# A change to a kernel

A Trainium2 kernel in Tile for eight cores. Each change is traced through the code before it is run; then its result is given, and at the end why.

## The inputs

From the reference program:

~~~python
kernel_name = 'mk_conv_seq_d1_conv_nchw512_5f3a53'
_drawn_inputs = setup_float32
def setup_float32(seed: int = 0):
    np.random.seed(seed)
    _w = jnp.asarray
    def _rec_inputs():
        import jax
        import jax.numpy as jnp
        _gk = jax.random.key(0)
        x = 7.22e-05 + 1 * jax.random.normal(jax.random.fold_in(_gk, 1), (16, 512, 32, 32), jnp.float32)
        return x
    x = _rec_inputs()
    def _L0_conv_setup():
        import jax, jax.numpy as jnp
        import numpy as np
        import math
        GROUPS = 32
        EPS = 1e-05
        NUM_HEADS = 8
        def group_norm(x, gamma, beta):
            B, C, T = x.shape
            xg = x.reshape(B, GROUPS, C // GROUPS, T)
            mean = xg.mean(axis=(2, 3), keepdims=True)
            var = xg.var(axis=(2, 3), keepdims=True)
            xn = (xg - mean) * jax.lax.rsqrt(var + EPS)
            return xn.reshape(B, C, T) * gamma[None, :, None] + beta[None, :, None]
        def qkv_attention(qkv, num_heads):
            B, C3, T = qkv.shape
            split = C3 // (3 * num_heads)
            q, k, v = jnp.split(qkv, 3, axis=1)
            scale = 1.0 / math.sqrt(math.sqrt(split))
            q = (q * scale).reshape(B * num_heads, split, T)
            k = (k * scale).reshape(B * num_heads, split, T)
            v = v.reshape(B * num_heads, split, T)
            w = jnp.einsum('bct,bcs->bts', q, k)
            w = jax.nn.softmax(w.astype(jnp.float32), axis=-1).astype(w.dtype)
            out = jnp.einsum('bts,bcs->bct', w, v)
            return out.reshape(B, -1, T)
        key = jax.random.key(0)
        ks = jax.random.split(key, 6)
        B, C, H, W = (16, 512, 32, 32)
        x = jax.random.normal(ks[0], (B, C, H, W), dtype=jnp.float32)
        gamma = jnp.ones((C,), jnp.float32)
        beta = jnp.zeros((C,), jnp.float32)
        w_qkv = jax.random.normal(ks[1], (3 * C, C), jnp.float32) * (1.0 / math.sqrt(C))
        b_qkv = jax.random.normal(ks[2], (3 * C,), jnp.float32) * 0.01
        w_proj = jax.random.normal(ks[3], (C, C), jnp.float32) * (1.0 / math.sqrt(C))
        b_proj = jax.random.normal(ks[4], (C,), jnp.float32) * 0.01
        return {'x': x, 'gamma': gamma, 'beta': beta, 'w_qkv': w_qkv, 'b_qkv': b_qkv, 'w_proj': w_proj, 'b_proj': b_proj}
    _L0_conv_all = _L0_conv_setup()
    _L0_conv_in = {k: v for k, v in _L0_conv_all.items() if k in ('gamma', 'beta', 'w_qkv', 'b_qkv', 'w_proj', 'b_proj', )}
    del _L0_conv_all
    return {
        "x": x,
        "L0_conv_gamma": _L0_conv_in["gamma"],
        "L0_conv_beta": _L0_conv_in["beta"],
        "L0_conv_w_qkv": _L0_conv_in["w_qkv"],
        "L0_conv_b_qkv": _L0_conv_in["b_qkv"],
        "L0_conv_w_proj": _L0_conv_in["w_proj"],
        "L0_conv_b_proj": _L0_conv_in["b_proj"],
    }
def setup_float32(seed=0):
    import zlib
    import numpy as np
    out = dict(_drawn_inputs(seed))
    spreads = {'L0_conv_gamma': (1.0, 0.2), 'L0_conv_beta': (0.0, 0.1)}
    factors = {'L0_conv_b_qkv': 5.983, 'L0_conv_b_proj': 6.11}
    for name, (base, spread) in spreads.items():
        noise = np.random.default_rng([zlib.crc32(name.encode()), seed]).standard_normal(out[name].shape)
        drawn = base * np.exp(spread * noise) if base else spread * noise
        out[name] = jnp.asarray(drawn.astype(out[name].dtype))
    for name, factor in factors.items():
        out[name] = (out[name] * factor).astype(out[name].dtype)
    return out
def setup_inputs():
    return {k: jnp.asarray(v).astype(jnp.bfloat16) for k, v in setup_float32(0).items()}
~~~

## The kernel

This version passes the check below.

~~~python
import concourse.bass as bass
from concourse import mybir
from concourse.libnrt import (
    PhysicalAddress,
    get_dma_mask_from_physical,
    logical_to_physical_core_id,
)
F32 = mybir.dt.float32
BF = mybir.dt.bfloat16
AF = mybir.ActivationFunctionType
ALU = mybir.AluOpType
ENG = mybir.EngineType
NCORES = 8
EPS = 1e-5
def input_shard_spec():
    return {}
def _rank0_route(arm):
    me = arm.logical % NCORES
    p0 = logical_to_physical_core_id(arm.logical - me, arm.node_id_4)
    return me, p0, PhysicalAddress.from_phys(p0).pnc
def _arrivals(arm, p0):
    total = 0
    for r in range(1, NCORES):
        src = logical_to_physical_core_id(arm.logical + r, arm.node_id_4)
        total += bin(get_dma_mask_from_physical(src, p0)).count("1")
    return total
def kernel(tc, ins, outs):
    nc = tc.nc
    x = ins["x"]
    gamma, beta = ins["L0_conv_gamma"], ins["L0_conv_beta"]
    w_qkv, b_qkv = ins["L0_conv_w_qkv"], ins["L0_conv_b_qkv"]
    w_proj, b_proj = ins["L0_conv_w_proj"], ins["L0_conv_b_proj"]
    out = outs[0]
    xv = x[:, :, :, :].rearrange("b (ct p) h w -> b ct p (h w)", p=128)
    outv = out[:, :, :, :].rearrange("bb (ot p) h w -> bb p ot (h w)", p=128)
    recv0 = nc.dram_tensor("recv_0", [8, 128, 4, 512], BF)
    recv1 = nc.dram_tensor("recv_1", [8, 128, 4, 512], BF)
    recv3 = nc.dram_tensor("recv_3", [8, 128, 4, 512], BF)
    with (
        tc.sbuf_pool(name="cst", bufs=1) as cst,
        tc.sbuf_pool(name="work", bufs=2) as work,
        tc.psum_pool(name="ps", bufs=2) as ps,
    ):
        recv2 = cst.tile([128, 4, 8, 512], BF, name="recv2")
        cc = tc.collective(
            replica_groups=[list(range(NCORES))],
            shared_outs=[recv0[:], recv1[:], recv3[:], recv2[:]],
            sems=7,
        )
        with cc as cc:
            body(tc, nc, cc, cst, work, ps, xv, outv, gamma, beta, w_qkv, b_qkv,
                 w_proj, b_proj, (recv0, recv1, recv3), recv2)
def body(tc, nc, cc, cst, work, ps, xv, outv, gamma, beta, w_qkv, b_qkv,
         w_proj, b_proj, rdram, recv2):
    ident = cst.tile([128, 128], BF, name="ident")
    nc.gpsimd.memset(ident[:], 0.0)
    nc.gpsimd.affine_select(
        out=ident[:], in_=ident[:], compare_op=ALU.not_equal, fill=1.0, base=0,
        pattern=[[-1, 128]], channel_multiplier=1)
    gmat = cst.tile([128, 8, 16], F32, name="gmat")
    nc.gpsimd.memset(gmat[:], 1.0 / 16.0)
    nc.gpsimd.affine_select(
        out=gmat[:], in_=gmat[:], compare_op=ALU.is_ge, fill=0.0, base=0,
        pattern=[[-16, 8], [0, 16]], channel_multiplier=1)
    nc.gpsimd.affine_select(
        out=gmat[:], in_=gmat[:], compare_op=ALU.is_ge, fill=0.0, base=15,
        pattern=[[16, 8], [0, 16]], channel_multiplier=-1)
    xn = [cst.tile([128, 4, 1024], BF, name=f"xn{b}") for b in range(2)]
    wnat = cst.tile([128, 16, 512], BF, name="wnat")
    prow = cst.tile([24, 128], BF, name="prow")
    par = cst.tile([128, 24], F32, name="par")
    parb = cst.tile([128, 24], BF, name="parb")
    wqkv_v = w_qkv[:, :].rearrange("(ot p) c -> p ot c", p=128)
    wproj_v = w_proj[:, :].rearrange("(ot p) c -> p ot c", p=128)
    nhalf = cst.tile([128, 4], F32, name="nhalf")
    nc.gpsimd.memset(nhalf[:], -0.5)
    pids = {nc.sync: nc.sync.partition_id(), nc.scalar: nc.scalar.partition_id()}
    def load_x(b, ct, eng):
        eng.dma_start(out=xn[b][:, ct, :], in_=xv[bass.ds(pids[eng] * 2 + b, 1), ct, :, :].rearrange("o p f -> (o p) f"))
    def load_w(o0, o1, eng):
        src = wqkv_v[:, o0:o1, :] if o1 <= 12 else wproj_v[:, o0 - 12:o1 - 12, :]
        eng.dma_start(out=wnat[:, o0:o1, :], in_=src)
    load_x(0, 0, nc.sync)
    load_x(0, 1, nc.scalar)
    load_x(0, 2, nc.sync)
    load_w(0, 1, nc.scalar)
    load_x(0, 3, nc.sync)
    load_w(4, 5, nc.scalar)
    nc.sync.dma_start(out=prow[0:4, :], in_=gamma[:].rearrange("(k p) -> k p", p=128))
    nc.sync.dma_start(out=prow[4:8, :], in_=beta[:].rearrange("(k p) -> k p", p=128))
    nc.sync.dma_start(out=prow[8:20, :], in_=b_qkv[:].rearrange("(k p) -> k p", p=128))
    nc.sync.dma_start(out=prow[20:24, :], in_=b_proj[:].rearrange("(k p) -> k p", p=128))
    load_w(8, 12, nc.sync)
    load_w(1, 2, nc.sync)
    load_w(5, 6, nc.sync)
    load_w(2, 4, nc.sync)
    load_w(6, 8, nc.sync)
    for ct in range(4):
        load_x(1, ct, nc.sync)
    load_w(12, 16, nc.sync)
    wT = cst.tile([128, 4, 1536], BF, name="wT")
    wpT = cst.tile([128, 4, 512], BF, name="wpT")
    vT = [cst.tile([128, 8, 8, 65], BF, name=f"vT{b}") for b in range(2)]
    for b in range(2):
        nc.gpsimd.memset(vT[b][:, :, :, 64:65], 1.0)
    def mm_tile(shape=(128, 512), dt=F32):
        return ps.tile(list(shape), dt, name="f", bufs=2)
    def wtrans(ot, copy):
        pt = mm_tile((128, 4, 128), BF)
        for ct in range(4):
            nc.tensor.transpose(pt[:, ct, :], wnat[:, ot, ct * 128:(ct + 1) * 128], ident[:])
        dst = wT[:, :, ot * 128:(ot + 1) * 128] if ot < 12 else \
            wpT[:, :, (ot - 12) * 128:(ot - 11) * 128]
        copy(dst, pt[:])
    def act_copy(o, i):
        nc.scalar.copy(o, i)
    def dve_copy(o, i):
        nc.vector.tensor_copy(o, i)
    gst = {}
    def gn_alloc(b):
        gst[b] = dict(
            st=cst.tile([128, 4, 2, 6], F32, name=f"bnst{b}"),
            mv=cst.tile([128, 4, 2], F32, name=f"mv{b}"),
            sq=cst.tile([128, 4], F32, name=f"sq{b}"),
            g=cst.tile([128, 4, 2], F32, name=f"g{b}"),
            sa=cst.tile([128, 4], F32, name=f"sa{b}"),
            sb=cst.tile([128, 4], F32, name=f"sb{b}"),
        )
    def gn_stats(b, ct, halves=(0, 1)):
        t = gst[b]
        for h in halves:
            nc.vector.bn_stats(t["st"][:, ct, h, :], xn[b][:, ct, h * 512:(h + 1) * 512])
        if 1 in halves:
            nc.vector.bn_aggr(t["mv"][:, ct, :], t["st"][:, ct, :, :].rearrange("p a b -> p (a b)"))
    def gn_coef(b):
        t = gst[b]
        mv, sq, g, sa, sb = t["mv"], t["sq"], t["g"], t["sa"], t["sb"]
        nc.vector.tensor_tensor(sq[:], mv[:, :, 0], mv[:, :, 0], ALU.mult)
        nc.vector.tensor_tensor(mv[:, :, 1], mv[:, :, 1], sq[:], ALU.add)
        gp = ps.tile([128, 4, 2], F32, name="f", bufs=2)
        nc.tensor.matmul(gp[:].rearrange("p a b -> p (a b)"),
                         gmat[:].rearrange("p a b -> p (a b)"),
                         mv[:].rearrange("p a b -> p (a b)"), start=True, stop=True)
        nc.vector.tensor_copy(g[:], gp[:])
        nc.vector.tensor_tensor(sq[:], g[:, :, 0], g[:, :, 0], ALU.mult)
        nc.vector.scalar_tensor_tensor(sa[:], g[:, :, 1], EPS, sq[:], ALU.add, ALU.subtract)
        nc.gpsimd.tensor_tensor(sa[:], sa[:], nhalf[:], ALU.pow)
        nc.vector.tensor_tensor(sb[:], g[:, :, 0], par[:, 0:4], ALU.mult)
        nc.vector.tensor_tensor(sb[:], sb[:], sa[:], ALU.mult)
        nc.vector.tensor_tensor(sa[:], sa[:], par[:, 0:4], ALU.mult)
        nc.vector.tensor_tensor(sb[:], par[:, 4:8], sb[:], ALU.subtract)
    def gn_apply(eng, b, ct, sl):
        t = gst[b]
        eng.tensor_scalar(xn[b][:, ct, sl], xn[b][:, ct, sl],
                          t["sa"][:, ct:ct + 1], t["sb"][:, ct:ct + 1], ALU.mult, ALU.add)
    q_t, k_t = {}, {}
    def alloc_qk(b, p):
        q_t[b, p] = work.tile([128, 1024], BF, name=f"q{p}", bufs=1)
        k_t[b, p] = work.tile([128, 1024], BF, name=f"k{p}", bufs=1)
    def qk_chunk(b, p, which, half):
        def run():
            if (b, p) not in q_t:
                alloc_qk(b, p)
            dst = (q_t if which == 0 else k_t)[b, p]
            ot = which * 4 + p
            pt = mm_tile()
            for ct in range(4):
                nc.tensor.matmul(pt[:], wT[:, ct, ot * 128:(ot + 1) * 128],
                                 xn[b][:, ct, half * 512:(half + 1) * 512],
                                 start=ct == 0, stop=ct == 3)
            nc.vector.tensor_scalar(dst[:, half * 512:(half + 1) * 512], pt[:],
                                    par[:, 8 + ot:9 + ot], None, ALU.add)
        return (1052, run)
    def v_chunk(b, tt):
        def run():
            pt = mm_tile()
            for ct in range(4):
                nc.tensor.matmul(pt[:], xn[b][:, ct, tt * 128:(tt + 1) * 128],
                                 wT[:, ct, 1024:1536], start=ct == 0, stop=ct == 3)
            nc.vector.tensor_copy(vT[b][:, tt, :, 0:64],
                                  pt[:].rearrange("p (h d) -> p h d", h=8))
        return (1052, run)
    pT, hsb = {}, {}
    hT = {}
    stage = {(b, tb): cst.tile([128, 4, 512], BF, name=f"stage{b}{tb}")
             for b in range(2) for tb in range(2)}
    bpc = cst.tile([128, 4], F32, name="bpc")
    def qk_step(b, tb, p, s):
        if s == 0:
            pT[b, tb, p] = work.tile([128, 8, 2, 512], BF, name="pT", bufs=3)
        sp = ps.tile([128, 2, 512], F32, name="s", bufs=3)
        for h in range(2):
            nc.tensor.matmul(sp[:, h, :], k_t[b, p][64 * h:64 * h + 64, s * 128:(s + 1) * 128],
                             q_t[b, p][64 * h:64 * h + 64, tb * 512:(tb + 1) * 512],
                             start=True, stop=True)
        return lambda: nc.scalar.activation(pT[b, tb, p][:, s, :, :], sp[:], AF.Exp, scale=0.125)
    def av_item(b, tb, p, tt):
        def run():
            u = (b, tb, p)
            pt = ps.tile([128, 2, 65], F32, name="f", bufs=2)
            if tt == 0:
                hsb[u] = work.tile([128, 4, 2, 64], BF, name="hsb", bufs=2)
            for h in range(2):
                for s in range(8):
                    nc.tensor.matmul(pt[:, h, :], pT[u][:, s, h, tt * 128:(tt + 1) * 128],
                                     vT[b][:, s, 2 * p + h, :], start=s == 0, stop=s == 7)
            rc = work.tile([128, 2], F32, name="rc", bufs=4)
            nc.vector.reciprocal(rc[:], pt[:, :, 64])
            nc.vector.tensor_tensor(hsb[u][:, tt, :, :], pt[:, :, 0:64],
                                    rc[:].unsqueeze(2).to_broadcast([128, 2, 64]), ALU.mult)
        return (530, run)
    def tr_item(b, tb, p):
        def run():
            u = (b, tb, p)
            pt = mm_tile((128, 4, 128), BF)
            for tt in range(4):
                nc.tensor.transpose(pt[:, tt, :], hsb[u][:, tt, :, :].rearrange("p a b -> p (a b)"),
                                    ident[:])
            if (b, tb) not in hT:
                hT[b, tb] = work.tile([128, 4, 512], BF, name="hT", bufs=3)
            nc.vector.tensor_copy(hT[b, tb][:, p, :], pt[:].rearrange("p a b -> p (a b)"))
        return (270, run)
    def proj_mm(pt, b, tb, ot, p0, p1):
        for p in range(p0, p1):
            nc.tensor.matmul(pt, wpT[:, p, ot * 128:(ot + 1) * 128], hT[b, tb][:, p, :],
                             start=p == 0, stop=p == 3)
    def proj_out(pt, b, tb, ot):
        nc.vector.scalar_tensor_tensor(stage[b, tb][:, ot, :], pt, bpc[:, ot:ot + 1],
                                       xn[b][:, ot, tb * 512:(tb + 1) * 512], ALU.add, ALU.add)
    def proj_chunk(b, tb, ot):
        def run():
            pt = mm_tile()
            proj_mm(pt[:], b, tb, ot, 0, 4)
            proj_out(pt[:], b, tb, ot)
        return (1052, run)
    def send(piece):
        if piece < 3:
            b, tb = divmod(piece, 2)
            buf = rdram[piece]
            src = stage[b, tb][:]
            dst = lambda r: buf[r]
            osl = lambda r: outv[2 * r + b, :, :, tb * 512:(tb + 1) * 512]
            acq = buf[:]
        else:
            ot = piece - 3
            src = stage[1, 1][:, ot, :]
            dst = lambda r: recv2[:, ot, r, :]
            osl = lambda r: outv[2 * r + 1, :, ot, 512:1024]
            acq = recv2[:, ot, :, :]
        for arm in tc.SwitchCoreId([ENG.Pool, ENG.SP]):
            me, p0, pnc = _rank0_route(arm)
            if me:
                cc.remote_dma(dst(me), src, remote_sem=cc.sems[piece], pid=pnc,
                              routing_id=arm.pa.rid,
                              dma_engine_mask=get_dma_mask_from_physical(arm.pa.phys, p0))
            else:
                if piece == 0:
                    cc.wait_entry_barrier(synchronizes=[r[:] for r in rdram] + [recv2[:]])
                nc.sync.dma_start(out=osl(0), in_=src)
                cc.wait_inc(cc.sems[piece], _arrivals(arm, p0), acquire=[acq])
                for r in range(1, NCORES):
                    nc.sync.dma_start(out=osl(r), in_=dst(r))
    units = [(0, tb, p) for p in range(4) for tb in range(2)] + \
            [(1, tb, p) for tb in range(2) for p in range(4)]
    junk = cst.tile([128, 512], BF, name="junk")
    def warm(n):
        jp = ps.tile([128, 512], F32, name="s", bufs=3)
        for _ in range(n):
            nc.tensor.matmul(jp[:], junk[:, 0:128], junk[:], start=True, stop=True)
    with tc.manual_schedule(engines={ENG.PE, ENG.Activation, ENG.DVE}):
        nc.vector.memset(junk[:], 0.0)
        gn_alloc(0)
        gn_alloc(1)
        acs = cst.tile([128, 2], F32, name="acs")
        scr = cst.tile([128, 1024], BF, name="scr")
        warm(10)
        gn_stats(0, 0)
        nc.scalar.activation(scr[:], xn[0][:, 1, :], AF.Identity, scale=1.0 / 1024, accum_out=acs[:, 0:1])
        nc.scalar.activation(scr[:], xn[0][:, 1, :], AF.Square, scale=1.0 / 32, accum_out=acs[:, 1:2])
        gn_stats(0, 2)
        wtrans(0, act_copy)
        gn_stats(0, 3)
        mv0 = gst[0]["mv"]
        nc.vector.tensor_copy(mv0[:, 1, 0:1], acs[:, 0:1])
        nc.vector.tensor_tensor(acs[:, 0:1], acs[:, 0:1], acs[:, 0:1], ALU.mult)
        nc.vector.tensor_tensor(mv0[:, 1, 1:2], acs[:, 1:2], acs[:, 0:1], ALU.subtract)
        wtrans(4, act_copy)
        pp = ps.tile([128, 24], BF, name="f", bufs=2)
        nc.tensor.transpose(pp[:], prow[:], ident[0:24, 0:24])
        nc.vector.tensor_copy(par[:], pp[:])
        warm(4)
        gn_coef(0)
        nc.vector.tensor_copy(parb[:], pp[:])
        for ct in range(4):
            gn_apply(nc.vector, 0, ct, slice(0, 512))
        for ct in range(4):
            gn_apply(nc.vector, 0, ct, slice(512, 1024))
        for c in (qk_chunk(0, 0, 0, 0), qk_chunk(0, 0, 1, 0), qk_chunk(0, 0, 1, 1),
                  qk_chunk(0, 0, 0, 1)):
            c[1]()
        def qk4(b, p):
            return [qk_chunk(b, p, w, h) for w, h in ((1, 0), (1, 1), (0, 0), (0, 1))]
        def wt(ot):
            return (270, lambda: wtrans(ot, dve_copy))
        def free(fn, *a):
            return (1, lambda: fn(*a))
        def bias_item():
            def run():
                pt = mm_tile((128, 4))
                for ot in range(4):
                    for p in range(4):
                        nc.tensor.matmul(pt[:, ot:ot + 1], wpT[:, p, ot * 128:(ot + 1) * 128],
                                         parb[:, 16 + p:17 + p], start=p == 0, stop=p == 3)
                nc.vector.tensor_tensor(bpc[:], pt[:], par[:, 20:24], ALU.add)
            return (400, run)
        def sends(piece):
            return (1, lambda: send(piece))
        seq = [wt(8), wt(9), wt(10), wt(11)] + [v_chunk(0, tt) for tt in range(8)] + \
            [wt(5), wt(1)] + qk4(0, 1)
        n01 = len(seq)
        seq += [wt(6), wt(2)] + qk4(0, 2) + [wt(7), wt(3)] + qk4(0, 3)
        for ct in range(4):
            for h in range(2):
                seq.insert(n01 - 2 + 2 * (2 * ct + h), free(gn_stats, 1, ct, (h,)))
        seq += [free(gn_coef, 1)]
        seq += [free(lambda ct: gn_apply(nc.gpsimd, 1, ct, slice(0, 1024)), ct) for ct in range(4)]
        seq += qk4(1, 0) + [v_chunk(1, tt) for tt in range(8)] + qk4(1, 1) + \
            [wt(12), wt(13), wt(14), wt(15), bias_item()] + qk4(1, 2) + qk4(1, 3) + \
            [proj_chunk(0, 0, ot) for ot in range(4)] + [sends(0)] + \
            [proj_chunk(0, 1, ot) for ot in range(4)] + [sends(1)] + \
            [proj_chunk(1, 0, ot) for ot in range(4)] + [sends(2)]
        def cost(l):
            return sum(c for c, _ in l)
        early = 6000
        quota = [7200, 7200] + [0] * 14
        rest = cost(seq) - 14400
        share = [3.6] * 9 + [2.4] * 5
        for k in range(14):
            quota[2 + k] = rest * share[k] / sum(share)
        qi, qspent, qlim = 0, 0, 0
        av_of = {u: [u - 2] for u in range(2, 11)}
        av_of[11] = [9, 10]
        for u in range(12, 16):
            av_of[u] = [u - 1]
        tr_of = {}
        for u, vs in av_of.items():
            for v in vs:
                tr_of.setdefault(u + 1, []).append(v)
        for u, (b, tb, p) in enumerate(units):
            mine = [tr_item(*units[v]) for v in tr_of.get(u, [])]
            for v in av_of.get(u, []):
                mine += [av_item(*units[v], tt) for tt in range(4)]
            qlim += quota[u]
            o = []
            while qi < len(seq) and (qspent + seq[qi][0] / 2 < qlim or u == 15):
                o.append(seq[qi])
                qspent += seq[qi][0]
                qi += 1
            merged, ci, co, mi, oi = [], 0, 0, 0, 0
            tm, to = max(1, cost(mine)), max(1, cost(o))
            while mi < len(mine) or oi < len(o):
                if oi >= len(o) or (mi < len(mine) and ci / tm <= co / to):
                    merged.append(mine[mi]); ci += mine[mi][0]; mi += 1
                else:
                    merged.append(o[oi]); co += o[oi][0]; oi += 1
            tot, spent, mi = cost(merged), 0, 0
            for s in range(0, 8, 2):
                ex = [qk_step(b, tb, p, s + k) for k in range(2)]
                for e in ex:
                    e()
                while mi < len(merged) and spent + merged[mi][0] / 2 <= tot * (s + 2) / 8:
                    merged[mi][1]()
                    spent += merged[mi][0]
                    mi += 1
            while mi < len(merged):
                merged[mi][1]()
                mi += 1
        tr_item(*units[14])[1]()
        acc = []
        for half in range(2):
            pt = ps.tile([128, 2, 512], F32, name="s", bufs=3)
            for k in range(2):
                proj_mm(pt[:, k, :], 1, 1, 2 * half + k, 0, 3)
                acc.append(pt[:, k, :])
        for tt in range(4):
            av_item(*units[15], tt)[1]()
        tr_item(*units[15])[1]()
        for ot in range(4):
            proj_mm(acc[ot], 1, 1, ot, 3, 4)
            proj_out(acc[ot], 1, 1, ot)
            send(3 + ot)
~~~

## The check

Each version is built for the chip and then run in the instruction-level simulator with its race detector on. The run must end, and the outputs must be finite and agree with the reference within bounds. A version can fail by a data race, a semaphore race, a deadlock, NaN or inf, wrong values, a read of memory that it has not written, or a refusal by the build. The simulator fills memory that was never written with NaN and refuses most reads of bytes that still belong to an earlier tile. Tile gives a tile its slot at its first write; tiles of one tag take their slots in the order in which the code first writes them, while other ready work may be reordered; a deadlock over slots is found when the kernel is built. The race detector takes semaphore waits and drains, with what follows from them, as order. Queue order serves between TensorE's matmuls and transposes, except in the row-tile case below; on another engine it does not order a compute instruction's write after an earlier compute instruction's read, whatever the distance. It also counts as data races, when nothing orders them, two engines on one PSUM bank and 32-partition quadrant, reads included; two matmuls from different row tiles of one tiling mode into one bank and quadrant; and two Pool instructions in which different Q7 cores both read or both write the same 16 partitions, the cores being counted from each operand's start partition. A wait on an engine's compute instruction covers its earlier compute instructions. Most reads of SBUF or PSUM bytes last written under another tensor's name are refused, padding included.

## Change 1, to the kernel above

~~~diff
--- before.py
+++ after.py
@@ -33,25 +33,25 @@
     out = outs[0]
     xv = x[:, :, :, :].rearrange("b (ct p) h w -> b ct p (h w)", p=128)
     outv = out[:, :, :, :].rearrange("bb (ot p) h w -> bb p ot (h w)", p=128)
-    recv0 = nc.dram_tensor("recv_0", [8, 128, 4, 512], BF)
-    recv1 = nc.dram_tensor("recv_1", [8, 128, 4, 512], BF)
-    recv3 = nc.dram_tensor("recv_3", [8, 128, 4, 512], BF)
+    rdram = [nc.dram_tensor(f"recv_{i}", [8, 128, 4, 512], BF) for i in range(3)]
     with (
         tc.sbuf_pool(name="cst", bufs=1) as cst,
         tc.sbuf_pool(name="work", bufs=2) as work,
         tc.psum_pool(name="ps", bufs=2) as ps,
     ):
-        recv2 = cst.tile([128, 4, 8, 512], BF, name="recv2")
+        rsb = [cst.tile([128, 8, 4, 256], BF, name="rsb0"),
+               cst.tile([128, 8, 2, 256], BF, name="rsb1"),
+               cst.tile([128, 8, 2, 256], BF, name="rsb2")]
         cc = tc.collective(
             replica_groups=[list(range(NCORES))],
-            shared_outs=[recv0[:], recv1[:], recv3[:], recv2[:]],
-            sems=7,
+            shared_outs=[r[:] for r in rdram] + [r[:] for r in rsb],
+            sems=6,
         )
         with cc as cc:
             body(tc, nc, cc, cst, work, ps, xv, outv, gamma, beta, w_qkv, b_qkv,
-                 w_proj, b_proj, (recv0, recv1, recv3), recv2)
+                 w_proj, b_proj, rdram, rsb)
 def body(tc, nc, cc, cst, work, ps, xv, outv, gamma, beta, w_qkv, b_qkv,
-         w_proj, b_proj, rdram, recv2):
+         w_proj, b_proj, rdram, rsb):
     ident = cst.tile([128, 128], BF, name="ident")
     nc.gpsimd.memset(ident[:], 0.0)
     nc.gpsimd.affine_select(
@@ -74,23 +74,25 @@
     wproj_v = w_proj[:, :].rearrange("(ot p) c -> p ot c", p=128)
     nhalf = cst.tile([128, 4], F32, name="nhalf")
     nc.gpsimd.memset(nhalf[:], -0.5)
-    pids = {nc.sync: nc.sync.partition_id(), nc.scalar: nc.scalar.partition_id()}
+    pids = {e: e.partition_id() for e in (nc.sync, nc.scalar)}
     def load_x(b, ct, eng):
-        eng.dma_start(out=xn[b][:, ct, :], in_=xv[bass.ds(pids[eng] * 2 + b, 1), ct, :, :].rearrange("o p f -> (o p) f"))
+        eng.dma_start(out=xn[b][:, ct, :],
+                      in_=xv[bass.ds(pids[eng] * 2 + b, 1), ct, :, :].rearrange("o p f -> (o p) f"))
     def load_w(o0, o1, eng):
         src = wqkv_v[:, o0:o1, :] if o1 <= 12 else wproj_v[:, o0 - 12:o1 - 12, :]
         eng.dma_start(out=wnat[:, o0:o1, :], in_=src)
     load_x(0, 0, nc.sync)
     load_x(0, 1, nc.scalar)
     load_x(0, 2, nc.sync)
-    load_w(0, 1, nc.scalar)
-    load_x(0, 3, nc.sync)
-    load_w(4, 5, nc.scalar)
-    nc.sync.dma_start(out=prow[0:4, :], in_=gamma[:].rearrange("(k p) -> k p", p=128))
-    nc.sync.dma_start(out=prow[4:8, :], in_=beta[:].rearrange("(k p) -> k p", p=128))
-    nc.sync.dma_start(out=prow[8:20, :], in_=b_qkv[:].rearrange("(k p) -> k p", p=128))
-    nc.sync.dma_start(out=prow[20:24, :], in_=b_proj[:].rearrange("(k p) -> k p", p=128))
-    load_w(8, 12, nc.sync)
+    load_x(0, 3, nc.scalar)
+    load_w(0, 1, nc.sync)
+    load_w(4, 5, nc.sync)
+    nc.gpsimd.dma_start(out=prow[0:4, :], in_=gamma[:].rearrange("(k p) -> k p", p=128))
+    nc.gpsimd.dma_start(out=prow[4:8, :], in_=beta[:].rearrange("(k p) -> k p", p=128))
+    nc.gpsimd.dma_start(out=prow[8:20, :], in_=b_qkv[:].rearrange("(k p) -> k p", p=128))
+    nc.gpsimd.dma_start(out=prow[20:24, :], in_=b_proj[:].rearrange("(k p) -> k p", p=128))
+    load_w(8, 10, nc.sync)
+    load_w(10, 12, nc.sync)
     load_w(1, 2, nc.sync)
     load_w(5, 6, nc.sync)
     load_w(2, 4, nc.sync)
@@ -116,137 +118,154 @@
         nc.scalar.copy(o, i)
     def dve_copy(o, i):
         nc.vector.tensor_copy(o, i)
-    gst = {}
-    def gn_alloc(b):
-        gst[b] = dict(
-            st=cst.tile([128, 4, 2, 6], F32, name=f"bnst{b}"),
-            mv=cst.tile([128, 4, 2], F32, name=f"mv{b}"),
-            sq=cst.tile([128, 4], F32, name=f"sq{b}"),
-            g=cst.tile([128, 4, 2], F32, name=f"g{b}"),
-            sa=cst.tile([128, 4], F32, name=f"sa{b}"),
-            sb=cst.tile([128, 4], F32, name=f"sb{b}"),
-        )
+    gst = [dict(
+        st=cst.tile([128, 4, 2, 6], F32, name=f"bnst{b}"),
+        mv=cst.tile([128, 4, 2], F32, name=f"mv{b}"),
+        sq=cst.tile([128, 4], F32, name=f"sq{b}"),
+        sa=cst.tile([128, 4], F32, name=f"sa{b}"),
+        sb=cst.tile([128, 4], F32, name=f"sb{b}"),
+    ) for b in range(2)]
     def gn_stats(b, ct, halves=(0, 1)):
         t = gst[b]
         for h in halves:
             nc.vector.bn_stats(t["st"][:, ct, h, :], xn[b][:, ct, h * 512:(h + 1) * 512])
         if 1 in halves:
             nc.vector.bn_aggr(t["mv"][:, ct, :], t["st"][:, ct, :, :].rearrange("p a b -> p (a b)"))
+    def gn_sq(b, sl):
+        t = gst[b]
+        nc.vector.tensor_tensor(t["sq"][:, sl], t["mv"][:, sl, 0], t["mv"][:, sl, 0], ALU.mult)
     def gn_coef(b):
         t = gst[b]
-        mv, sq, g, sa, sb = t["mv"], t["sq"], t["g"], t["sa"], t["sb"]
-        nc.vector.tensor_tensor(sq[:], mv[:, :, 0], mv[:, :, 0], ALU.mult)
-        nc.vector.tensor_tensor(mv[:, :, 1], mv[:, :, 1], sq[:], ALU.add)
+        mv, sq, sa, sb = t["mv"], t["sq"], t["sa"], t["sb"]
         gp = ps.tile([128, 4, 2], F32, name="f", bufs=2)
-        nc.tensor.matmul(gp[:].rearrange("p a b -> p (a b)"),
-                         gmat[:].rearrange("p a b -> p (a b)"),
-                         mv[:].rearrange("p a b -> p (a b)"), start=True, stop=True)
-        nc.vector.tensor_copy(g[:], gp[:])
-        nc.vector.tensor_tensor(sq[:], g[:, :, 0], g[:, :, 0], ALU.mult)
-        nc.vector.scalar_tensor_tensor(sa[:], g[:, :, 1], EPS, sq[:], ALU.add, ALU.subtract)
+        gm = gmat[:].rearrange("p a b -> p (a b)")
+        nc.tensor.matmul(gp[:].rearrange("p a b -> p (a b)"), gm,
+                         mv[:].rearrange("p a b -> p (a b)"), start=True, stop=False)
+        nc.tensor.matmul(gp[:, :, 1], gm, sq[:], start=False, stop=True)
+        nc.vector.tensor_copy(sb[:], gp[:, :, 0])
+        nc.vector.tensor_tensor(sq[:], sb[:], gp[:, :, 0], ALU.mult)
+        nc.vector.scalar_tensor_tensor(sa[:], gp[:, :, 1], EPS, sq[:], ALU.add, ALU.subtract)
         nc.gpsimd.tensor_tensor(sa[:], sa[:], nhalf[:], ALU.pow)
-        nc.vector.tensor_tensor(sb[:], g[:, :, 0], par[:, 0:4], ALU.mult)
+        nc.vector.tensor_tensor(sb[:], sb[:], par[:, 0:4], ALU.mult)
         nc.vector.tensor_tensor(sb[:], sb[:], sa[:], ALU.mult)
         nc.vector.tensor_tensor(sa[:], sa[:], par[:, 0:4], ALU.mult)
         nc.vector.tensor_tensor(sb[:], par[:, 4:8], sb[:], ALU.subtract)
     def gn_apply(eng, b, ct, sl):
         t = gst[b]
-        eng.tensor_scalar(xn[b][:, ct, sl], xn[b][:, ct, sl],
-                          t["sa"][:, ct:ct + 1], t["sb"][:, ct:ct + 1], ALU.mult, ALU.add)
-    q_t, k_t = {}, {}
-    def alloc_qk(b, p):
-        q_t[b, p] = work.tile([128, 1024], BF, name=f"q{p}", bufs=1)
-        k_t[b, p] = work.tile([128, 1024], BF, name=f"k{p}", bufs=1)
+        v = xn[b][:, ct, sl]
+        if eng is nc.scalar:
+            eng.activation(v, v, AF.Identity, scale=t["sa"][:, ct:ct + 1], bias=t["sb"][:, ct:ct + 1])
+        else:
+            eng.tensor_scalar(v, v, t["sa"][:, ct:ct + 1], t["sb"][:, ct:ct + 1], ALU.mult, ALU.add)
+    q_t = {(b, p): None for b in range(2) for p in range(4)}
+    k_t = dict(q_t)
     def qk_chunk(b, p, which, half):
-        def run():
-            if (b, p) not in q_t:
-                alloc_qk(b, p)
-            dst = (q_t if which == 0 else k_t)[b, p]
-            ot = which * 4 + p
-            pt = mm_tile()
-            for ct in range(4):
-                nc.tensor.matmul(pt[:], wT[:, ct, ot * 128:(ot + 1) * 128],
-                                 xn[b][:, ct, half * 512:(half + 1) * 512],
-                                 start=ct == 0, stop=ct == 3)
-            nc.vector.tensor_scalar(dst[:, half * 512:(half + 1) * 512], pt[:],
-                                    par[:, 8 + ot:9 + ot], None, ALU.add)
-        return (1052, run)
+        d = (q_t, k_t)[which]
+        if d[b, p] is None:
+            d[b, p] = work.tile([128, 1024], BF, name=f"{'qk'[which]}{p}", bufs=1)
+        ot = which * 4 + p
+        pt = mm_tile()
+        for ct in range(4):
+            nc.tensor.matmul(pt[:], wT[:, ct, ot * 128:(ot + 1) * 128],
+                             xn[b][:, ct, half * 512:(half + 1) * 512],
+                             start=ct == 0, stop=ct == 3)
+        nc.vector.tensor_scalar(d[b, p][:, half * 512:(half + 1) * 512], pt[:],
+                                par[:, 8 + ot:9 + ot], None, ALU.add)
     def v_chunk(b, tt):
-        def run():
-            pt = mm_tile()
-            for ct in range(4):
-                nc.tensor.matmul(pt[:], xn[b][:, ct, tt * 128:(tt + 1) * 128],
-                                 wT[:, ct, 1024:1536], start=ct == 0, stop=ct == 3)
-            nc.vector.tensor_copy(vT[b][:, tt, :, 0:64],
-                                  pt[:].rearrange("p (h d) -> p h d", h=8))
-        return (1052, run)
-    pT, hsb = {}, {}
-    hT = {}
-    stage = {(b, tb): cst.tile([128, 4, 512], BF, name=f"stage{b}{tb}")
-             for b in range(2) for tb in range(2)}
+        pt = mm_tile()
+        for ct in range(4):
+            nc.tensor.matmul(pt[:], xn[b][:, ct, tt * 128:(tt + 1) * 128],
+                             wT[:, ct, 1024:1536], start=ct == 0, stop=ct == 3)
+        nc.vector.tensor_copy(vT[b][:, tt, :, 0:64], pt[:].rearrange("p (h d) -> p h d", h=8))
+    blocks = [(0, 0, 512), (0, 512, 512), (1, 0, 512), (1, 512, 256), (1, 768, 256)]
+    units = [(k, p) for k in range(5) for p in range(4)]
+    steps, first, last = [], [], []
+    for u, (k, p) in enumerate(units):
+        first.append(len(steps))
+        steps += [(u, i) for i in range(8 if blocks[k][2] == 512 else 4)]
+        last.append(len(steps) - 1)
+    pT, hsb, hT = {}, {}, {}
+    stage = [cst.tile([128, 4, w], BF, name=f"stage{k}") for k, (_, _, w) in enumerate(blocks)]
     bpc = cst.tile([128, 4], F32, name="bpc")
-    def qk_step(b, tb, p, s):
-        if s == 0:
-            pT[b, tb, p] = work.tile([128, 8, 2, 512], BF, name="pT", bufs=3)
+    def ptv(u):
+        w = blocks[units[u][0]][2]
+        return pT[u][:].rearrange("p (s h t) -> p s h t", s=8, h=2)if w == 512 else \
+            pT[u][:, 0:4096].rearrange("p (s h t) -> p s h t", s=8, h=2)
+    def qk_step(u, i):
+        k, p = units[u]
+        b, t0, w = blocks[k]
+        n = 512 // w
+        if i == 0:
+            pT[u] = work.tile([128, 8192], BF, name="pT", bufs=3)
         sp = ps.tile([128, 2, 512], F32, name="s", bufs=3)
-        for h in range(2):
-            nc.tensor.matmul(sp[:, h, :], k_t[b, p][64 * h:64 * h + 64, s * 128:(s + 1) * 128],
-                             q_t[b, p][64 * h:64 * h + 64, tb * 512:(tb + 1) * 512],
-                             start=True, stop=True)
-        return lambda: nc.scalar.activation(pT[b, tb, p][:, s, :, :], sp[:], AF.Exp, scale=0.125)
-    def av_item(b, tb, p, tt):
-        def run():
-            u = (b, tb, p)
-            pt = ps.tile([128, 2, 65], F32, name="f", bufs=2)
-            if tt == 0:
-                hsb[u] = work.tile([128, 4, 2, 64], BF, name="hsb", bufs=2)
+        for j in range(n):
+            s = i * n + j
+            for h in range(2):
+                nc.tensor.matmul(sp[:, h, j * w:(j + 1) * w],
+                                 k_t[b, p][64 * h:64 * h + 64, s * 128:(s + 1) * 128],
+                                 q_t[b, p][64 * h:64 * h + 64, t0:t0 + w],
+                                 start=True, stop=True)
+        return lambda: nc.scalar.activation(
+            ptv(u)[:, i * n:(i + 1) * n, :, :],
+            sp[:].rearrange("p h (j t) -> p j h t", j=n), AF.Exp, scale=0.125)
+    def av_mm(pt, u, a, h, tt, s, start, stop):
+        k, p = units[u]
+        nc.tensor.matmul(pt[:, a, h, :], ptv(u)[:, s, h, tt * 128:(tt + 1) * 128],
+                         vT[blocks[k][0]][:, s, 2 * p + h, :], start=start, stop=stop)
+    def av_norm(pt, u, t2):
+        rc = work.tile([128, 2, 2], F32, name="rc", bufs=4)
+        nc.vector.reciprocal(rc[:], pt[:, :, :, 64])
+        nc.vector.tensor_tensor(hsb[u][:, 2 * t2:2 * t2 + 2, :, :], pt[:, :, :, 0:64],
+                                rc[:].unsqueeze(3).to_broadcast([128, 2, 2, 64]), ALU.mult)
+    def av_tile(u, t2):
+        if t2 == 0:
+            hsb[u] = work.tile([128, 4, 2, 64], BF, name="hsb", bufs=3)
+        return ps.tile([128, 2, 2, 65], F32, name="f", bufs=2)
+    def av_item(u, t2):
+        pt = av_tile(u, t2)
+        for a in range(2):
             for h in range(2):
                 for s in range(8):
-                    nc.tensor.matmul(pt[:, h, :], pT[u][:, s, h, tt * 128:(tt + 1) * 128],
-                                     vT[b][:, s, 2 * p + h, :], start=s == 0, stop=s == 7)
-            rc = work.tile([128, 2], F32, name="rc", bufs=4)
-            nc.vector.reciprocal(rc[:], pt[:, :, 64])
-            nc.vector.tensor_tensor(hsb[u][:, tt, :, :], pt[:, :, 0:64],
-                                    rc[:].unsqueeze(2).to_broadcast([128, 2, 64]), ALU.mult)
-        return (530, run)
-    def tr_item(b, tb, p):
-        def run():
-            u = (b, tb, p)
-            pt = mm_tile((128, 4, 128), BF)
-            for tt in range(4):
-                nc.tensor.transpose(pt[:, tt, :], hsb[u][:, tt, :, :].rearrange("p a b -> p (a b)"),
-                                    ident[:])
-            if (b, tb) not in hT:
-                hT[b, tb] = work.tile([128, 4, 512], BF, name="hT", bufs=3)
-            nc.vector.tensor_copy(hT[b, tb][:, p, :], pt[:].rearrange("p a b -> p (a b)"))
-        return (270, run)
-    def proj_mm(pt, b, tb, ot, p0, p1):
-        for p in range(p0, p1):
-            nc.tensor.matmul(pt, wpT[:, p, ot * 128:(ot + 1) * 128], hT[b, tb][:, p, :],
-                             start=p == 0, stop=p == 3)
-    def proj_out(pt, b, tb, ot):
-        nc.vector.scalar_tensor_tensor(stage[b, tb][:, ot, :], pt, bpc[:, ot:ot + 1],
-                                       xn[b][:, ot, tb * 512:(tb + 1) * 512], ALU.add, ALU.add)
-    def proj_chunk(b, tb, ot):
-        def run():
-            pt = mm_tile()
-            proj_mm(pt[:], b, tb, ot, 0, 4)
-            proj_out(pt[:], b, tb, ot)
-        return (1052, run)
+                    av_mm(pt, u, a, h, 2 * t2 + a, s, s == 0, s == 7)
+        av_norm(pt, u, t2)
+    def tr_item(u):
+        k, p = units[u]
+        n = blocks[k][2] // 128
+        pt = mm_tile((128, n, 128), BF)
+        for tt in range(n):
+            nc.tensor.transpose(pt[:, tt, :], hsb[u][:, tt, :, :].rearrange("p a b -> p (a b)"), ident[:])
+        if k not in hT:
+            hT[k] = work.tile([128, 4, 512], BF, name="hT", bufs=2)
+        nc.vector.tensor_copy(hT[k][:, p, 0:n * 128], pt[:].rearrange("p a b -> p (a b)"))
+    def proj_mm(pt, k, ot, p, **kw):
+        nc.tensor.matmul(pt, wpT[:, p, ot * 128:(ot + 1) * 128], hT[k][:, p, 0:blocks[k][2]], **kw)
+    def proj_chunk(k, ot):
+        b, t0, w = blocks[k]
+        pt = mm_tile((128, w))
+        for p in range(4):
+            proj_mm(pt[:], k, ot, p, start=p == 0, stop=p == 3)
+        nc.vector.scalar_tensor_tensor(stage[k][:, ot, :], pt[:], bpc[:, ot:ot + 1],
+                                       xn[b][:, ot, t0:t0 + w], ALU.add, ALU.add)
+    def bias_item():
+        pt = mm_tile((128, 4))
+        for ot in range(4):
+            for p in range(4):
+                nc.tensor.matmul(pt[:, ot:ot + 1], wpT[:, p, ot * 128:(ot + 1) * 128],
+                                 parb[:, 16 + p:17 + p], start=p == 0, stop=p == 3)
+        nc.vector.tensor_tensor(bpc[:], pt[:], par[:, 20:24], ALU.add)
     def send(piece):
         if piece < 3:
-            b, tb = divmod(piece, 2)
-            buf = rdram[piece]
-            src = stage[b, tb][:]
+            k, buf, ots = piece, rdram[piece], slice(0, 4)
             dst = lambda r: buf[r]
-            osl = lambda r: outv[2 * r + b, :, :, tb * 512:(tb + 1) * 512]
             acq = buf[:]
         else:
-            ot = piece - 3
-            src = stage[1, 1][:, ot, :]
-            dst = lambda r: recv2[:, ot, r, :]
-            osl = lambda r: outv[2 * r + 1, :, ot, 512:1024]
-            acq = recv2[:, ot, :, :]
+            k, buf = min(piece, 4), rsb[piece - 3]
+            ots = slice(0, 4) if piece == 3 else slice(2 * piece - 8, 2 * piece - 6)
+            dst = lambda r: buf[:, r, :, :]
+            acq = buf[:]
+        b, t0, w = blocks[k]
+        src = stage[k][:, ots, :]
+        osl = lambda r: outv[2 * r + b, :, ots, t0:t0 + w]
         for arm in tc.SwitchCoreId([ENG.Pool, ENG.SP]):
             me, p0, pnc = _rank0_route(arm)
             if me:
@@ -255,137 +274,153 @@
                               dma_engine_mask=get_dma_mask_from_physical(arm.pa.phys, p0))
             else:
                 if piece == 0:
-                    cc.wait_entry_barrier(synchronizes=[r[:] for r in rdram] + [recv2[:]])
+                    cc.wait_entry_barrier(synchronizes=[r[:] for r in rdram] + [r[:] for r in rsb])
                 nc.sync.dma_start(out=osl(0), in_=src)
                 cc.wait_inc(cc.sems[piece], _arrivals(arm, p0), acquire=[acq])
                 for r in range(1, NCORES):
                     nc.sync.dma_start(out=osl(r), in_=dst(r))
-    units = [(0, tb, p) for p in range(4) for tb in range(2)] + \
-            [(1, tb, p) for tb in range(2) for p in range(4)]
+    items, byname = [], {}
+    def item(name, cost, fn, *args, ready=0, dl=999, preds=()):
+        it = dict(name=name, cost=cost, run=lambda: fn(*args), ready=ready, dl=dl,
+                  preds=[byname[q] for q in preds if q in byname], slot=None)
+        items.append(it)
+        byname[name] = it
+    MM, TR = 1052, 270
+    for ot in (9, 10, 11):
+        item(("wt", ot), TR, wtrans, ot, dve_copy)
+    for tt in range(8):
+        item(("v", 0, tt), MM, v_chunk, 0, tt, preds=[("wt", o) for o in (8, 9, 10, 11)])
+    for p in range(4):
+        for w, h in ((1, 0), (0, 0), (1, 1), (0, 1)):
+            if p == 0 and h == 0:
+                continue
+            if h == 0:
+                item(("wt", 4 * w + p), TR, wtrans, 4 * w + p, dve_copy)
+            need = first[p] + (4 if w == 1 and h == 1 else 0) if (w, h) != (0, 1) else first[4 + p]
+            item(("qk", 0, p, w, h), MM, qk_chunk, 0, p, w, h, dl=need - 3,
+                 preds=[("wt", 4 * w + p)])
+    for ct in range(4):
+        for h in range(2):
+            item(("st", ct, h), 1, gn_stats, 1, ct, (h,), ready=4 + 4 * ct + 2 * h)
+    item("sq", 1, gn_sq, 1, slice(0, 4), preds=[("st", ct, h) for ct in range(4) for h in range(2)])
+    item("coef", 30, gn_coef, 1, preds=["sq"], dl=24)
+    for ct in range(4):
+        item(("ap", ct), 1, gn_apply, nc.gpsimd, 1, ct, slice(0, 1024), preds=["coef"])
+    aps = [("ap", ct) for ct in range(4)]
+    for tt in range(8):
+        item(("v", 1, tt), MM, v_chunk, 1, tt, preds=aps, ready=36)
+    for p in range(4):
+        for w, h in ((1, 0), (0, 0), (1, 1), (0, 1)):
+            need = first[8 + p] + (4 if w == 1 and h == 1 else 0) if (w, h) != (0, 1) else first[12 + p]
+            rdy = last[4 + p] + 1 if w == 0 or True else 36
+            item(("qk", 1, p, w, h), MM, qk_chunk, 1, p, w, h, dl=need - 3, ready=rdy, preds=aps)
+    for ot in range(12, 16):
+        item(("wt", ot), TR, wtrans, ot, dve_copy, ready=24)
+    item("bias", 300, bias_item, preds=[("wt", o) for o in range(12, 16)])
+    nlast = len(units) - 1
+    for u, (k, p) in enumerate(units[:-1]):
+        n = blocks[k][2] // 256
+        b = blocks[k][0]
+        lim = first[u + 3] if u + 3 <= nlast else 128
+        for t2 in range(n):
+            item(("av", u, t2), 1060, av_item, u, t2, ready=last[u] + 4, dl=lim,
+                 preds=[("v", b, tt) for tt in range(8)])
+        item(("tr", u), 66 * 2 * n, tr_item, u, preds=[("av", u, t2) for t2 in range(n)], dl=lim + 4)
+        if p == 3:
+            for ot in range(4):
+                item(("pj", k, ot), MM * n // 2, proj_chunk, k, ot,
+                     preds=["bias"] + [("tr", u - q) for q in range(4)], dl=lim + 14)
+            item(("send", k), 1, send, k, preds=[("pj", k, ot) for ot in range(4)], dl=lim + 16)
+    for it in reversed(items):
+        for q in it["preds"]:
+            q["dl"] = min(q["dl"], it["dl"] - 3)
     junk = cst.tile([128, 512], BF, name="junk")
+    scr = cst.tile([128, 1024], BF, name="scr")
     def warm(n):
         jp = ps.tile([128, 512], F32, name="s", bufs=3)
         for _ in range(n):
             nc.tensor.matmul(jp[:], junk[:, 0:128], junk[:], start=True, stop=True)
+    slot_no = [0]
+    def emit(it):
+        for q in it["preds"]:
+            if q["slot"] is None:
+                emit(q)
+        it["run"]()
+        it["slot"] = slot_no[0]
+        items.remove(it)
     with tc.manual_schedule(engines={ENG.PE, ENG.Activation, ENG.DVE}):
         nc.vector.memset(junk[:], 0.0)
-        gn_alloc(0)
-        gn_alloc(1)
-        acs = cst.tile([128, 2], F32, name="acs")
-        scr = cst.tile([128, 1024], BF, name="scr")
-        warm(10)
+        nc.vector.memset(gst[0]["sq"][:], 0.0)
+        nc.scalar.activation(scr[:, 0:1], junk[:, 0:1], AF.Exp)
+        warm(12)
         gn_stats(0, 0)
-        nc.scalar.activation(scr[:], xn[0][:, 1, :], AF.Identity, scale=1.0 / 1024, accum_out=acs[:, 0:1])
-        nc.scalar.activation(scr[:], xn[0][:, 1, :], AF.Square, scale=1.0 / 32, accum_out=acs[:, 1:2])
+        mv0 = gst[0]["mv"]
+        nc.scalar.activation(scr[:], xn[0][:, 1, :], AF.Identity, scale=1.0 / 1024, accum_out=mv0[:, 1, 0:1])
+        nc.scalar.activation(scr[:], xn[0][:, 1, :], AF.Square, scale=1.0 / 32, accum_out=mv0[:, 1, 1:2])
+        gn_sq(0, slice(0, 1))
         gn_stats(0, 2)
         wtrans(0, act_copy)
+        wtrans(4, act_copy)
         gn_stats(0, 3)
-        mv0 = gst[0]["mv"]
-        nc.vector.tensor_copy(mv0[:, 1, 0:1], acs[:, 0:1])
-        nc.vector.tensor_tensor(acs[:, 0:1], acs[:, 0:1], acs[:, 0:1], ALU.mult)
-        nc.vector.tensor_tensor(mv0[:, 1, 1:2], acs[:, 1:2], acs[:, 0:1], ALU.subtract)
-        wtrans(4, act_copy)
-        pp = ps.tile([128, 24], BF, name="f", bufs=2)
+        pp = ps.tile([128, 24], BF, name="s", bufs=3)
         nc.tensor.transpose(pp[:], prow[:], ident[0:24, 0:24])
+        gn_sq(0, slice(2, 4))
         nc.vector.tensor_copy(par[:], pp[:])
-        warm(4)
+        warm(3)
         gn_coef(0)
         nc.vector.tensor_copy(parb[:], pp[:])
-        for ct in range(4):
-            gn_apply(nc.vector, 0, ct, slice(0, 512))
-        for ct in range(4):
-            gn_apply(nc.vector, 0, ct, slice(512, 1024))
-        for c in (qk_chunk(0, 0, 0, 0), qk_chunk(0, 0, 1, 0), qk_chunk(0, 0, 1, 1),
-                  qk_chunk(0, 0, 0, 1)):
-            c[1]()
-        def qk4(b, p):
-            return [qk_chunk(b, p, w, h) for w, h in ((1, 0), (1, 1), (0, 0), (0, 1))]
-        def wt(ot):
-            return (270, lambda: wtrans(ot, dve_copy))
-        def free(fn, *a):
-            return (1, lambda: fn(*a))
-        def bias_item():
-            def run():
-                pt = mm_tile((128, 4))
-                for ot in range(4):
-                    for p in range(4):
-                        nc.tensor.matmul(pt[:, ot:ot + 1], wpT[:, p, ot * 128:(ot + 1) * 128],
-                                         parb[:, 16 + p:17 + p], start=p == 0, stop=p == 3)
-                nc.vector.tensor_tensor(bpc[:], pt[:], par[:, 20:24], ALU.add)
-            return (400, run)
-        def sends(piece):
-            return (1, lambda: send(piece))
-        seq = [wt(8), wt(9), wt(10), wt(11)] + [v_chunk(0, tt) for tt in range(8)] + \
-            [wt(5), wt(1)] + qk4(0, 1)
-        n01 = len(seq)
-        seq += [wt(6), wt(2)] + qk4(0, 2) + [wt(7), wt(3)] + qk4(0, 3)
-        for ct in range(4):
-            for h in range(2):
-                seq.insert(n01 - 2 + 2 * (2 * ct + h), free(gn_stats, 1, ct, (h,)))
-        seq += [free(gn_coef, 1)]
-        seq += [free(lambda ct: gn_apply(nc.gpsimd, 1, ct, slice(0, 1024)), ct) for ct in range(4)]
-        seq += qk4(1, 0) + [v_chunk(1, tt) for tt in range(8)] + qk4(1, 1) + \
-            [wt(12), wt(13), wt(14), wt(15), bias_item()] + qk4(1, 2) + qk4(1, 3) + \
-            [proj_chunk(0, 0, ot) for ot in range(4)] + [sends(0)] + \
-            [proj_chunk(0, 1, ot) for ot in range(4)] + [sends(1)] + \
-            [proj_chunk(1, 0, ot) for ot in range(4)] + [sends(2)]
-        def cost(l):
-            return sum(c for c, _ in l)
-        early = 6000
-        quota = [7200, 7200] + [0] * 14
-        rest = cost(seq) - 14400
-        share = [3.6] * 9 + [2.4] * 5
-        for k in range(14):
-            quota[2 + k] = rest * share[k] / sum(share)
-        qi, qspent, qlim = 0, 0, 0
-        av_of = {u: [u - 2] for u in range(2, 11)}
-        av_of[11] = [9, 10]
-        for u in range(12, 16):
-            av_of[u] = [u - 1]
-        tr_of = {}
-        for u, vs in av_of.items():
-            for v in vs:
-                tr_of.setdefault(u + 1, []).append(v)
-        for u, (b, tb, p) in enumerate(units):
-            mine = [tr_item(*units[v]) for v in tr_of.get(u, [])]
-            for v in av_of.get(u, []):
-                mine += [av_item(*units[v], tt) for tt in range(4)]
-            qlim += quota[u]
-            o = []
-            while qi < len(seq) and (qspent + seq[qi][0] / 2 < qlim or u == 15):
-                o.append(seq[qi])
-                qspent += seq[qi][0]
-                qi += 1
-            merged, ci, co, mi, oi = [], 0, 0, 0, 0
-            tm, to = max(1, cost(mine)), max(1, cost(o))
-            while mi < len(mine) or oi < len(o):
-                if oi >= len(o) or (mi < len(mine) and ci / tm <= co / to):
-                    merged.append(mine[mi]); ci += mine[mi][0]; mi += 1
-                else:
-                    merged.append(o[oi]); co += o[oi][0]; oi += 1
-            tot, spent, mi = cost(merged), 0, 0
-            for s in range(0, 8, 2):
-                ex = [qk_step(b, tb, p, s + k) for k in range(2)]
-                for e in ex:
-                    e()
-                while mi < len(merged) and spent + merged[mi][0] / 2 <= tot * (s + 2) / 8:
-                    merged[mi][1]()
-                    spent += merged[mi][0]
-                    mi += 1
-            while mi < len(merged):
-                merged[mi][1]()
-                mi += 1
-        tr_item(*units[14])[1]()
-        acc = []
-        for half in range(2):
-            pt = ps.tile([128, 2, 512], F32, name="s", bufs=3)
-            for k in range(2):
-                proj_mm(pt[:, k, :], 1, 1, 2 * half + k, 0, 3)
-                acc.append(pt[:, k, :])
-        for tt in range(4):
-            av_item(*units[15], tt)[1]()
-        tr_item(*units[15])[1]()
+        wtrans(8, act_copy)
+        warm(12)
+        for h in range(2):
+            for ct in range(4):
+                gn_apply(nc.scalar if ct % 2 else nc.vector, 0, ct, slice(h * 512, h * 512 + 512))
+        qk_chunk(0, 0, 1, 0)
+        qk_chunk(0, 0, 0, 0)
+        g, allow = 0, 0.0
+        while g < len(steps):
+            n = min(2, len(steps) - g)
+            rem = sum(it["cost"] for it in items) / (len(steps) - g)
+            ex = [qk_step(*steps[g + j]) for j in range(n)]
+            for e in ex:
+                e()
+            g += n
+            slot_no[0] += 1
+            allow += rem * n
+            for it in sorted(items, key=lambda it: it["dl"]):
+                if it["slot"] is None and it["dl"] < g + 2:
+                    allow -= it["cost"]
+                    emit(it)
+            while True:
+                c = [it for it in items if it["ready"] <= g and
+                     all(q["slot"] is not None and q["slot"] < slot_no[0] for q in it["preds"])]
+                c = [it for it in c if it["cost"] / 2 < allow or it["cost"] <= 1]
+                if not c:
+                    break
+                it = min(c, key=lambda it: it["dl"])
+                allow -= it["cost"]
+                emit(it)
+        k = 4
+        b, t0, w = blocks[k]
+        u = nlast
+        while items:
+            emit(min(items, key=lambda it: it["dl"]))
+        acc = ps.tile([128, 4, 256], F32, name="s", bufs=3)
         for ot in range(4):
-            proj_mm(acc[ot], 1, 1, ot, 3, 4)
-            proj_out(acc[ot], 1, 1, ot)
-            send(3 + ot)
+            nc.tensor.matmul(acc[:, ot, :], ident[:], xn[b][:, ot, t0:t0 + w], start=ot % 2 == 0, stop=False)
+            for p in range(3):
+                proj_mm(acc[:, ot, :], k, ot, p, start=False, stop=False)
+        pt = av_tile(u, 0)
+        for s in range(8):
+            for a in range(2):
+                for h in range(2):
+                    av_mm(pt, u, a, h, a, s, s + a + h == 0, s + a + h == 9)
+        av_norm(pt, u, 0)
+        tr_item(u)
+        for e in range(2):
+            for ot in (2 * e, 2 * e + 1):
+                proj_mm(acc[:, ot, :], k, ot, 3, start=False, stop=ot % 2 == 1)
+            ot = 2 * e
+            nc.vector.tensor_scalar(stage[k][:, ot, :], acc[:, ot, :], bpc[:, ot:ot + 1], None, ALU.add)
+            ot += 1
+            nc.scalar.activation(stage[k][:, ot, :], acc[:, ot, :], AF.Identity, bias=bpc[:, ot:ot + 1])
+            send(4 + e)
~~~

### Trace

1. Hunks in order.
   - Buffers: `recv2` becomes `rsb`, three SBUF tiles, and `sems` goes 7 to 6.
   - Loads: the `prow` DMAs move to gpsimd, and x and weight loads change queue.
   - GroupNorm: tile `g` is dropped. `gn_coef` gets two matmuls into `gp`, and `gn_apply` gains an ACT form.
   - Blocks: five, with widths 512, 512, 512, 256, 256. `pT` is flat; `av_item` handles two token tiles; `hsb` has bufs 3 and `hT` bufs 2.
   - `send`: pieces 0..5.
   - Scheduler: items with `ready`, `dl` and `preds`.
   - Prologue: `pp` moves to tag "s", and the statistics of ct 1 go straight into `mv0`.
   - Tail: `acc` is [128,4,256] in two banks, seeded through `ident`.

2. Space. `rsb` is 16 + 8 + 8 KiB, equal to the old `recv2` at 32 KiB. `stage` is 3×4096 + 2×2048 = 16384 bytes, as before. `pT` stays at 16 KiB × 3. `hsb` grows 1 KiB and `hT` shrinks 4 KiB. PSUM is f 2×1 bank plus s 3×2 banks, which is 8. No growth.

3. Does `gn_coef` still form E[x²]? For ct 0, 2, 3, `mv` holds mean and variance and `sq` holds mean². For ct 1, ACT writes sum(x/1024) and sum((x/32)²) = E[x²], while `sq[:,1]` is 0 from `nc.vector.memset(gst[0]["sq"][:], 0.0)`, because `gn_sq` covers only slices 0:1 and 2:4. The first matmul starts the bank and writes all 8 columns. The second has `start=False` on `gp[:, :, 1]`, where the bits are now set, so it adds. Then `sb` is the mean, `sq` the mean squared, and `sa` var + EPS. Each DVE op has one PSUM input. `sb` then becomes mean·gamma·rstd and `beta - sb`. Correct.

4. Score step at width 256: n = 2, s = 2i + j. `sp[:, h, j*w:(j+1)*w]` puts row tile h in bank h only, so row tiles never share a bank. A second `start=True` in bank h clears bits, not data. All 1024 columns are written. The Exp input "p j h t" is [128,2,2,256], matching `ptv(u)[:, 2i:2i+2]`. Steps total 12×8 + 8×4 = 128, and every `first` is a multiple of 4, so pairs never straddle a unit.

5. Are k and q ready before use? At g=0 steps 0 and 1 are issued, with half 0 emitted earlier. At g=2, `dl < 4` forces qk(0,0,1,1), whose dl is 4-3 = 1, before step 4. For p=2, dl = 13 is forced at g=12, before step 16. For b=1, p=0, dl = 61 is forced at g=60, before step 64. Its slot `q0` needs unit 4's reads, which end at step 39, and `ready` is 40. No slot cycle.

6. `pT`, bufs 3: unit u+3 needs every av of unit u. Its dl is at most `first[u+3]`, forced at g = first[u+3] or sooner, before that step. Units 17, 18, 19 hold the last three slots, and av 17 and 18 have dl 128, forced at g=128. `av_item` pulls its v chunks through `preds`.

7. Can `hsb`, bufs 3, lock? av(u) needs tr(u-3), whose dl is first[u]+4. av(u) is ready at first[u]+11 for width 512 and first[u]+7 for width 256. tr(u-3) precedes it. Unit 19 comes after `while items` empties the list.

8. `hT`, bufs 2: tr(4k) needs all of pj(k-2). For k=2, pj(0) has dl 48+13 = 61 against av(8) ready at 75. For k=3, 93 against 103. For k=4, pj(2) has dl 104+13 = 117, forced at g=116, against av(16) ready at 119. Each projection is emitted first, so no cycle is possible.

9. PSUM prologue, tag "s": jp, pp, jp, jp, then sp. The fourth tile reuses the first jp's slot, which has no reader. A later sp reuses `pp`'s slot, and `parb` is copied from `pp` before that. `prow` has all 24 partitions written by the four gpsimd DMAs before the transpose.

10. `av_item` groups run one after another, so each `start` clears bits of finished sums only. In the tail the order is interleaved, with start only at s+a+h = 0. The Trainium skill (PSUM) says a first_mm clears the bits of the whole bank and later matmuls overwrite where bits are clear. `pt` is 1040 bytes, one bank, so the other three regions overwrite at s=0 and add after. The stop flag lands at s=7, a=h=1; the same page says last_mm has no observable effect. Multiply operands [128,2,2,64] have mergeable dims.

11. `acc`: 256 fp32 columns per ot, ot 0 and 1 in bank 0, ot 2 and 3 in bank 1. `start=ot % 2 == 0` clears once per bank. ot 1's identity matmul finds clear bits and overwrites, and later ones add. The residual comes from `ident` times xn, so dropping the xn add from the output ops is right. `bpc` is added once per ot.

12. Do DVE on `acc[:, 2e]` and ACT on `acc[:, 2e+1]` race? They are two engines on one bank and all quadrants, and the check counts reads. Tile tracks dependencies by bank within one tensor and serializes any pair of engines on a bank, read pairs included. Both accesses are under `acc`, so an order is generated. PE's e=1 writes go to the other bank.

13. Sends. Pieces 0..3 are items, 4 and 5 the tail. Piece 3: [128,4,256] both sides. Piece 5: `ots` = 2:4, `rsb[2][:, r]` [128,2,256], output t0 = 768. Every piece has its own semaphore, and `acquire` covers all bytes later read, r from 1 to 7. send(0), dl 64, precedes send(1), whose av(7) is ready only at 67, so the entry barrier stays first. Pool's `gn_apply` for b=1 follows coef (dl 24), before the first Pool arm.

14. Scheduler mechanics: `sorted` makes a copy, `emit` skips nothing with `slot` None, and `items.remove` compares distinct names. Cost-1 items run out, so the inner loop ends.

15. Forecast: slots, operand shapes and flags hold together. The riskiest new access is the paired DVE and ACT read of one `acc` bank, closed by Tile's bank-level order within a tensor. The single start per bank is second, closed by the cleared bits. A pass is expected.

Verdict before the run: it passes the check (chance of passing: 77 in 100).

### Result

The version passed the check.

## Why change 1 passed

A near version was refused by the build:

~~~text
AssertionError: tensor_tensor: in0 and in1 cannot both be in PSUM; an instruction reads at most one non-scalar input from PSUM (copy one to SBUF first)
~~~

From that version to this one:

~~~diff
--- before.py
+++ after.py
@@ -143,8 +143,9 @@
                          mv[:].rearrange("p a b -> p (a b)"), start=True, stop=False)
         nc.tensor.matmul(gp[:, :, 1], gm, sq[:], start=False, stop=True)
-        nc.vector.tensor_tensor(sq[:], gp[:, :, 0], gp[:, :, 0], ALU.mult)
+        nc.vector.tensor_copy(sb[:], gp[:, :, 0])
+        nc.vector.tensor_tensor(sq[:], sb[:], gp[:, :, 0], ALU.mult)
         nc.vector.scalar_tensor_tensor(sa[:], gp[:, :, 1], EPS, sq[:], ALU.add, ALU.subtract)
         nc.gpsimd.tensor_tensor(sa[:], sa[:], nhalf[:], ALU.pow)
-        nc.vector.tensor_tensor(sb[:], gp[:, :, 0], par[:, 0:4], ALU.mult)
+        nc.vector.tensor_tensor(sb[:], sb[:], par[:, 0:4], ALU.mult)
         nc.vector.tensor_tensor(sb[:], sb[:], sa[:], ALU.mult)
         nc.vector.tensor_tensor(sa[:], sa[:], par[:, 0:4], ALU.mult)
@@ -208,10 +209,8 @@
             ptv(u)[:, i * n:(i + 1) * n, :, :],
             sp[:].rearrange("p h (j t) -> p j h t", j=n), AF.Exp, scale=0.125)
-    def av_mm(pt, u, a, tt, s):
+    def av_mm(pt, u, a, h, tt, s, start, stop):
         k, p = units[u]
-        b = blocks[k][0]
-        for h in range(2):
-            nc.tensor.matmul(pt[:, a, h, :], ptv(u)[:, s, h, tt * 128:(tt + 1) * 128],
-                             vT[b][:, s, 2 * p + h, :], start=s == 0, stop=s == 7)
+        nc.tensor.matmul(pt[:, a, h, :], ptv(u)[:, s, h, tt * 128:(tt + 1) * 128],
+                         vT[blocks[k][0]][:, s, 2 * p + h, :], start=start, stop=stop)
     def av_norm(pt, u, t2):
         rc = work.tile([128, 2, 2], F32, name="rc", bufs=4)
@@ -226,6 +225,7 @@
         pt = av_tile(u, t2)
         for a in range(2):
-            for s in range(8):
-                av_mm(pt, u, a, 2 * t2 + a, s)
+            for h in range(2):
+                for s in range(8):
+                    av_mm(pt, u, a, h, 2 * t2 + a, s, s == 0, s == 7)
         av_norm(pt, u, t2)
     def tr_item(u):
@@ -407,5 +407,5 @@
         acc = ps.tile([128, 4, 256], F32, name="s", bufs=3)
         for ot in range(4):
-            nc.tensor.matmul(acc[:, ot, :], ident[:], xn[b][:, ot, t0:t0 + w], start=True, stop=False)
+            nc.tensor.matmul(acc[:, ot, :], ident[:], xn[b][:, ot, t0:t0 + w], start=ot % 2 == 0, stop=False)
             for p in range(3):
                 proj_mm(acc[:, ot, :], k, ot, p, start=False, stop=False)
@@ -413,12 +413,14 @@
         for s in range(8):
             for a in range(2):
-                av_mm(pt, u, a, a, s)
+                for h in range(2):
+                    av_mm(pt, u, a, h, a, s, s + a + h == 0, s + a + h == 9)
         av_norm(pt, u, 0)
         tr_item(u)
-        for ot in range(4):
-            proj_mm(acc[:, ot, :], k, ot, 3, start=False, stop=True)
-            if ot % 2:
-                nc.scalar.activation(stage[k][:, ot, :], acc[:, ot, :], AF.Identity, bias=bpc[:, ot:ot + 1])
-                send(4 + ot // 2)
-            else:
-                nc.vector.tensor_scalar(stage[k][:, ot, :], acc[:, ot, :], bpc[:, ot:ot + 1], None, ALU.add)
+        for e in range(2):
+            for ot in (2 * e, 2 * e + 1):
+                proj_mm(acc[:, ot, :], k, ot, 3, start=False, stop=ot % 2 == 1)
+            ot = 2 * e
+            nc.vector.tensor_scalar(stage[k][:, ot, :], acc[:, ot, :], bpc[:, ot:ot + 1], None, ALU.add)
+            ot += 1
+            nc.scalar.activation(stage[k][:, ot, :], acc[:, ot, :], AF.Identity, bias=bpc[:, ot:ot + 1])
+            send(4 + e)
~~~

The build's rule, stated in its message and in the Trainium skill's PSUM page, is that an instruction reads at most one non-scalar input from PSUM. The easiest place to break it was the squared group mean in `gn_coef`, because the tile `g` that once held an SBUF copy of the whole matmul result is gone. The near version squared the mean with `gp[:, :, 0]` as both inputs, and the build refused it.

Here `nc.vector.tensor_copy(sb[:], gp[:, :, 0])` puts the mean in SBUF. The next line multiplies `sb[:]` by `gp[:, :, 0]`, one PSUM input. The variance line reads only `gp[:, :, 1]` from PSUM, and `sb` then serves as the mean.

The near version also differs in start flags: it put `start=True` on every `acc` column group, and `s == 0` on four groups interleaved in the tail's `pt`. By the PSUM page each such start clears the bank's bits, so an open group would overwrite its partial sum. No run shows this, since the build stopped first (not run). In this version the tail starts once per bank, and `av_item` finishes each group before the next start.

The trace in hindsight. Step 3 decided it: it noted that each DVE operation has one PSUM input. Steps 10 and 11 rightly close the start flags.

Step 8's "dl 48+13 = 61" holds. For block 0, u=3, lim is first[6] = 48, so pj starts at 62; its successor send, dl 64, lowers it to 61 in the backward pass. Step 7's "whose dl is first[u]+4" holds too: the projections' dl lies too late for the backward pass to lower that of any transpose. Step 14's "`emit` skips nothing with `slot` None" describes only predecessors, correctly.



The pass settles the slot order of `hsb` and `hT` for the build, and the shared `acc` bank for the detector; neither settles the chip.

To carry over. When a change drops the SBUF copy of a PSUM result, check each VectorE instruction that now reads the PSUM tile for two tensor inputs from PSUM, a square of one operand included.
